# A change to a kernel

A Trainium2 kernel in Tile. Each change is traced through the code before it is run; then its result is given, and at the end why.

## The inputs

The reference program's inputs, by name, type and shape:

~~~text
x: float32 [8, 512, 2048]
ctx_4096: float32 [8, 512, 2048]
mask_Bx1x4096_ff1: float32 [8, 1, 2048]
g_xattn: float32 [1]
g_ffn: float32 [1]
L0_xattn_Wq: float32 [256, 512]
L0_xattn_bq: float32 [256]
L0_xattn_Wk: float32 [256, 512]
L0_xattn_bk: float32 [256]
L0_xattn_Wv: float32 [256, 512]
L0_xattn_bv: float32 [256]
L0_xattn_Wo: float32 [512, 256]
L0_xattn_bo: float32 [512]
L0_ffn_router_weight: float32 [64, 2048]
L0_ffn_router_bias: float32 [64]
L0_ffn_expert_bias: float32 [64, 2048]
~~~

## The kernel

This version passes the check below. Parts that the changes do not touch are left out, as marked.

~~~python
import math
from contextlib import ExitStack
import concourse.bass as bass
import concourse.tile as tile
from concourse import mybir
from concourse.masks import make_identity
from concourse._compat import with_exitstack
F32 = mybir.dt.float32
BF16 = mybir.dt.bfloat16
AF = mybir.ActivationFunctionType
ALU = mybir.AluOpType
AX = mybir.AxisListType
PSUM = bass.MemoryType.PSUM
P = 128
EPS = 1e-5
NEG = -1e9
def bf16_terms(value, n):
    import ml_dtypes
    terms = []
    for _ in range(n):
# ... lines 21 to 46 left out
):
    nc = tc.nc
    B, D, S = x.shape
    DK = wqT.shape[1]
    E = eb.shape[0]
    H = 8
    DH = DK // H
    W = P
    NM = D // P
    NE = DK // P
    HR = P // DH
    CW = 512
    NCH = S // CW
    NPP = 2
    HW = NPP * W
    NH = CW // HW
    NK = S // P
    KC = CW // P
    NC = B * NCH
    NG = NC * NH
    SPB = NCH * NH
    SW = 512
    scale = 1.0 / math.sqrt(DH)
    const = ctx.enter_context(tc.tile_pool(name="const", bufs=1))
    work = ctx.enter_context(tc.tile_pool(name="work", bufs=2))
    small = ctx.enter_context(tc.tile_pool(name="small", bufs=2))
    ps_sc = ctx.enter_context(tc.tile_pool(name="ps_sc", bufs=1, space=PSUM))
    ps_tr = ctx.enter_context(tc.tile_pool(name="ps_tr", bufs=2, space=PSUM))
    ps_mm = ctx.enter_context(tc.tile_pool(name="ps_mm", bufs=2, space=PSUM))
    ctx.enter_context(tc.manual_schedule())
    def columns(ch):
        return slice((ch % NCH) * CW, (ch % NCH + 1) * CW)
    def rows_of(t, b, cs):
        return t[b, :, cs].rearrange("(m p) s -> p m s", p=P)
    raw, xn, cxs, mks, xr = {}, {}, {}, {}, {}
    def load_raw(b, i):
        m, j = i // (S // SW), i % (S // SW)
        t = work.tile([P, SW], F32, tag="raw", name=f"raw_{b}_{i}")
        nc.sync.dma_start(t, x[b, m * P : (m + 1) * P, j * SW : (j + 1) * SW])
        raw[b, i] = t
    def load_xn(ch):
        t = work.tile([P, NM, CW], F32, tag="xn", name=f"xn_{ch}")
        nc.sync.dma_start(t, rows_of(x, ch // NCH, columns(ch)))
        xn[ch] = t
    def load_cx(ch, h, queue=nc.sync):
        t = work.tile([P, NM, HW], F32, tag="cx", name=f"cx_{ch}_{h}")
        s0 = (ch % NCH) * CW + h * HW
        queue.dma_start(t, rows_of(c, ch // NCH, slice(s0, s0 + HW)))
        cxs[ch, h] = t
    def load_mask(ch):
        t = work.tile([P, CW], F32, tag="mk", name=f"mk_{ch}", bufs=3)
        nc.sync.dma_start(t, masks[ch // NCH, :, columns(ch)].to_broadcast([P, CW]))
        mks[ch] = t
    def load_xr(ch, queue=nc.sync):
        t = work.tile([P, NM, CW], F32, tag="xr", name=f"xr_{ch}", bufs=6)
        queue.dma_start(t, rows_of(x, ch // NCH, columns(ch)))
        xr[ch] = t
# ... lines 104 to 106 left out
    wo_sb = const.tile([P, NE, D], F32, name="wo_sb")
    rw_sb = const.tile([P, NK, E], F32, name="rw_sb")
    eb_sb = const.tile([2 * E, S], F32, name="eb_sb")
    bv_sb = const.tile([P, DK], F32, name="bv_sb")
    rb_sb = const.tile([P, E], F32, name="rb_sb")
# ... lines 112 to 115 left out
    for j in range(NCH):
        xr[j] = work.tile([P, NM, CW], F32, tag="xr", name=f"xr_{j}", bufs=6)
    def load_first_x(m):
        for j in range(NCH):
            queue_ = nc.sync if j < NCH // 2 else nc.scalar
# ... lines 121 to 140 left out
    def load_later_weights():
        nc.sync.dma_start(wo_sb, woT.rearrange("(t p) d -> p t d", p=P))
        nc.sync.dma_start(rw_sb, rwT.rearrange("(k p) e -> p k e", p=P))
        for i in range(2):
            nc.sync.dma_start(eb_sb[i * E : (i + 1) * E, :], eb)
    ident = const.tile([P, P], F32, name="ident")
    make_identity(nc, ident)
    ident2 = const.tile([P, E], F32, name="ident2")
    for i in range(2):
        nc.vector.tensor_copy(
            ident2[i * E : (i + 1) * E, :], ident[i * E : (i + 1) * E, i * E : (i + 1) * E]
# ... lines 152 to 158 left out
    d1, d2 = slice(0, NM // 2), slice(NM // 2, NM)
# ... lines 160 to 162 left out
    def weight_sums():
        nc.gpsimd.tensor_tensor(ws1, w21, w22, ALU.add)
# ... lines 165 to 171 left out
    tgates = const.tile([P, 2], F32, name="tgates")
    rwsum = const.tile([P, E], F32, name="rwsum")
    spare = const.tile([P, 1], F32, name="spare")
    def table_of_exps():
        nc.scalar.activation(spare, half[:, 0:1], AF.Exp)
    st1, ln1, st2, lns, nmrs = {}, {}, {}, {}, {}
    def aggregate(st, n, name, m0=0, m1=NM):
        if name not in lns:
            lns[name] = (
                small.tile([P, NM, 2], F32, tag="mv", name=f"mv{name}", bufs=4),
                small.tile([P, NM], F32, tag="var", name=f"v{name}"),
                small.tile([P, NM], F32, tag="rstd", name=f"rs{name}", bufs=4),
                small.tile([P, NM], F32, tag="newton", name=f"y{name}"),
                small.tile([P, NM], F32, tag="nmean", name=f"nmean{name}", bufs=4),
            )
        mv, v, r = lns[name][:3]
        ms = slice(m0, m1)
        for m in range(m0, m1):
            nc.vector.bn_aggr(mv[:, m, :], st[:, m, :n, :])
        nc.vector.tensor_scalar(v[:, ms], mv[:, ms, 1], EPS, None, ALU.add)
        nc.gpsimd.tensor_tensor(r[:, ms], v[:, ms], half[:, ms], ALU.pow)
    def refine(name, m0=0, m1=NM):
        mv, v, r, y, nmean = lns[name]
        ms = slice(m0, m1)
        nc.vector.tensor_tensor(y[:, ms], r[:, ms], r[:, ms], ALU.mult)
        nc.vector.tensor_tensor(y[:, ms], y[:, ms], v[:, ms], ALU.mult)
        nc.vector.tensor_scalar(y[:, ms], y[:, ms], -0.5, 1.5, ALU.mult, ALU.add)
        nc.vector.tensor_tensor(r[:, ms], r[:, ms], y[:, ms], ALU.mult)
        nc.vector.tensor_scalar(nmean[:, ms], mv[:, ms, 0], -1.0, None, ALU.mult)
        if m1 == NM:
            del lns[name]
        return nmean, r
    def statistics(b, m, piece, x_):
        if b not in st1:
            st1[b] = small.tile([P, NM, S // 512, 6], F32, tag="st1", name=f"st1_{b}")
        nc.vector.bn_stats(st1[b][:, m, piece, :], x_)
    def stats_x(b, i):
        per = S // SW
        m, j = i // per, i % per
        t = raw.pop((b, i))
        for k in range(SW // 512):
            statistics(b, m, j * (SW // 512) + k, t[:, k * 512 : (k + 1) * 512])
    def norm(ch, ms=range(NM), engines=None):
        nmean, rs = ln1[ch // NCH]
        if ch // NCH not in nmrs and not engines:
            nmr = small.tile([P, NM], F32, tag="nmr", name=f"nmr_{ch}")
            nc.vector.tensor_tensor(nmr, nmean, rs, ALU.mult)
            nmrs[ch // NCH] = nmr
        source = xr[ch] if ch < NCH else xn[ch]
        if ch not in xn:
            xn[ch] = work.tile([P, NM, CW], F32, tag="xn", name=f"xn_{ch}")
        for m in ms:
            e = engines[m % 2] if engines else nc.scalar
            if e is nc.scalar:
                e.activation(
                    xn[ch][:, m, :], source[:, m, :], AF.Identity,
                    bias=nmrs[ch // NCH][:, m : m + 1], scale=rs[:, m : m + 1],
                )
                continue
            e.tensor_scalar(
                xn[ch][:, m, :], source[:, m, :], nmean[:, m : m + 1], rs[:, m : m + 1],
                ALU.add, ALU.mult,
            )
    xts = {}
    c1, c2 = slice(0, CW // 2), slice(CW // 2, CW)
    def sums_of_x(ch, k):
        b11, b12 = xn[ch][:, d1, c1], xn[ch][:, d1, c2]
        b21, b22 = xn[ch][:, d2, c1], xn[ch][:, d2, c2]
        if k == 0:
            xts[ch] = work.tile([P, 3, NM // 2, CW // 2], F32, tag="xt", name=f"xt_{ch}", bufs=1)
        t2, t3, t4 = (xts[ch][:, i, :, :] for i in range(3))
        if k == 0:
            nc.gpsimd.tensor_tensor(t3, b22, b12, ALU.subtract)
        elif k == 1:
            nc.gpsimd.tensor_tensor(t2, t3, b11, ALU.add)
        else:
            nc.gpsimd.tensor_tensor(b12, b12, b11, ALU.subtract)
            nc.gpsimd.tensor_tensor(t4, t2, b21, ALU.subtract)
    qss, kss, vTs, m01s, mnegs = {}, {}, {}, {}, {}
    def mask(ch):
        m01 = work.tile([P, CW], F32, tag="m01", name=f"m01_{ch}", bufs=1)
        nc.vector.tensor_scalar(m01, mks[ch], 0.0, scale, ALU.is_gt, ALU.mult)
        mneg = work.tile([P, CW], BF16, tag="mneg", name=f"mneg_{ch}")
        nc.vector.tensor_scalar(mneg, m01, 0.0, None, ALU.is_equal)
        m01s[ch], mnegs[ch] = m01, mneg
    def new_queries_and_keys(ch):
        qss[ch] = work.tile([P, NE, CW], F32, tag="qs", name=f"qs_{ch}")
        kss[ch] = work.tile([P, NE, CW], F32, tag="ks", name=f"ks_{ch}")
    late = []
    def product(shape, name, r=None):
        if late:
            late.append(late.pop(0))
            r = late[0]
        if r is not None:
            return ps_sc.tile(shape, F32, tag=f"sc{r}", name=name)
        return ps_mm.tile(shape, F32, tag="mm", name=name)
    def first_queries_and_keys():
        new_queries_and_keys(0)
        parts = [(w, e, product([P, CW], f"pf_{i}_{e}", NE * i + e))
                 for i, w in enumerate((wq_sb, wk_sb)) for e in range(NE)]
        for m0 in range(0, NM, 2):
            for i, (w, e, pt) in enumerate(parts):
                for m in (m0, m0 + 1):
                    nc.tensor.matmul(
                        pt, w[:, m, e * P : (e + 1) * P], xn[0][:, m, :],
# ... lines 277 to 280 left out
                if i < NE:
                    nc.scalar.activation(
                        qss[0][:, e, :], pt, AF.Identity, bias=bq_sb[:, e : e + 1]
                    )
                else:
                    nc.vector.scalar_tensor_tensor(
                        kss[0][:, e, :], pt, bk_sb[:, e : e + 1], m01s[0], ALU.add, ALU.mult
                    )
            yield
    def queries_and_keys(ch, e, between):
        if e == 0:
            new_queries_and_keys(ch)
        es = slice(e * P, (e + 1) * P)
        x_, t_ = xn[ch], xts[ch]
        q, k = qss[ch][:, e, :], kss[ch][:, e, :]
        bq_, bk_ = bq_sb[:, e : e + 1], bk_sb[:, e : e + 1]
        s1, s5, u2, u4 = (
            work.tile([P, CW // 2], F32, tag=t, name=f"{t}_{ch}_{e}", bufs=1)
            for t in ("s1", "s5", "u2", "u4")
        )
        banks = [product([P, 2, CW // 2], f"qk_{ch}_{e}_0")]
        def block(i, w_, xb):
            out_ = banks[i // 2][:, i % 2, :]
            for j in range(NM // 2):
                nc.tensor.matmul(
                    out_, w_[:, j, es], xb[:, j, :], start=(j == 0), stop=(j == NM // 2 - 1)
                )
            return out_
        p1 = block(0, w11, x_[:, d1, c1])
# ... lines 310 to 322 stand in the diff
        u3 = work.tile([P, CW // 2], F32, tag="s1", name=f"u3_{ch}_{e}", bufs=1)
# ... lines 324 to 330 stand in the diff
        nc.vector.tensor_tensor(k, k, m01s[ch], ALU.mult)
    pvs = {}
    def values(ch, h, i, r=None):
        if (ch, h) not in pvs:
            pvs[ch, h] = product([P, NPP, DK], f"pv_{ch}_{h}", r)
        cx, pv = cxs[ch, h], pvs[ch, h]
        for m in range(NM):
            nc.tensor.matmul(
                pv[:, i, :], cx[:, m, i * W : (i + 1) * W], wv_sb[:, m, :],
                start=(m == 0), stop=(m == NM - 1),
            )
    def values_out(ch, h):
        pv = pvs.pop((ch, h))
        del cxs[ch, h]
        vT = work.tile([P, NPP, DK], F32, tag="vT", name=f"vT_{ch}_{h}", bufs=4)
        nc.vector.tensor_tensor(vT, pv, bv_sb[:, None, :].to_broadcast([P, NPP, DK]), ALU.add)
# ... lines 347 to 349 left out
    e1, e2 = slice(0, P), slice(P, DK)
    v11, v12, v21, v22 = wv_sb[:, d1, e1], wv_sb[:, d1, e2], wv_sb[:, d2, e1], wv_sb[:, d2, e2]
    def sums_of_wv():
        nc.gpsimd.tensor_tensor(wt3, v22, v12, ALU.subtract)
        nc.gpsimd.tensor_tensor(v12, v12, v11, ALU.subtract)
        nc.gpsimd.tensor_tensor(wt2, v22, v12, ALU.subtract)
        nc.gpsimd.tensor_tensor(wt4, v21, wt2, ALU.subtract)
        nc.vector.tensor_tensor(bv_sb[:, e2], bv_sb[:, e2], bv_sb[:, e1], ALU.subtract)
    css = {}
    def sums_of_c(ch):
        a11, a21, a22 = cxs[ch, 0][:, d1, :], cxs[ch, 1][:, d1, :], cxs[ch, 1][:, d2, :]
        t1, t2 = css[ch] = [
            work.tile([P, NM // 2, HW], F32, tag=f"cs{i}", name=f"cs{i}_{ch}", bufs=1)
            for i in (1, 2)
        ]
        nc.gpsimd.tensor_tensor(t1, a21, a22, ALU.add)
        nc.gpsimd.tensor_tensor(t2, t1, a11, ALU.subtract)
        nc.gpsimd.tensor_tensor(a21, a11, a21, ALU.subtract)
    def values_by_seven(ch, between, banks=range(4)):
        banks = list(banks)
        c0, c1_ = cxs[ch, 0], cxs[ch, 1]
        t1, t2 = css.pop(ch)
        vt = []
        for h in range(NH):
            vTs[ch, h] = work.tile([P, NPP, DK], F32, tag="vT", name=f"vT_{ch}_{h}", bufs=4)
            vt.append(vTs[ch, h])
        s1, s5, u2, u4 = (
            work.tile([P, NPP, P], F32, tag=t, name=f"v{t}_{ch}", bufs=1)
            for t in ("s1", "s5", "u2", "u4")
        )
        def pair(*ops):
            pv = product([P, len(ops), NPP, P], f"pv_{ch}_{len(banks)}", banks.pop(0))
            for n, (a, w_) in enumerate(ops):
# ... lines 383 to 391 left out
        nc.vector.tensor_tensor(s1, p1, bias[0], ALU.add)
        nc.vector.tensor_tensor(u2, p6, s1, ALU.add)
        nc.gpsimd.tensor_tensor(t2, c0[:, d2, :], t2, ALU.subtract)
        between(0)
        p2, p5 = pair((c0[:, d2, :], v21), (t1, v12))
        nc.vector.tensor_tensor(vt[0][:, :, e1], p2, s1, ALU.add)
        nc.vector.tensor_tensor(s5, p5, bias[1], ALU.add)
        nc.gpsimd.tensor_tensor(u4, u2, s5, ALU.add)
        between(1)
        p7, p3 = pair((c1_[:, d1, :], wt3), (t2, v22))
        u3 = work.tile([P, NPP, P], F32, tag="s1", name=f"vu3_{ch}", bufs=1)
        nc.vector.tensor_tensor(u3, p7, u2, ALU.add)
        nc.vector.tensor_tensor(vt[0][:, :, e2], p3, u4, ALU.add)
        nc.gpsimd.tensor_tensor(vt[1][:, :, e2], u3, s5, ALU.add)
        between(2)
        (p4,) = pair((c1_[:, d2, :], wt4))
        nc.vector.tensor_tensor(vt[1][:, :, e1], p4, u3, ALU.add)
        del cxs[ch, 0], cxs[ch, 1]
    pairs = {}
    def scores(g):
        ch, h = g // NH, g % NH
        sc = [ps_sc.tile([P, NPP, NE, W], F32, tag=f"sc{r}", name=f"sc_{g}_{r}") for r in range(HR)]
        rows = [slice(r * DH, (r + 1) * DH) for r in range(HR)]
# ... lines 415 to 421 left out
        for i in range(NPP):
            ws = slice(h * HW + i * W, h * HW + (i + 1) * W)
# ... lines 424 to 429 left out
        nmx = small.tile([P, HR, NPP, NE], F32, tag="nmx", name=f"nmx_{g}")
        at = [work.tile([P, H, W], F32, tag="at", name=f"at_{g}_{i}", bufs=4) for i in range(NPP)]
        rsum = small.tile([P, NPP, H], F32, tag="rsum", name=f"rsum_{g}")
        pairs[g] = {"sc": sc, "nmx": nmx, "at": at, "rsum": rsum, "atT": {}}
    def maxima(g, rs):
        p = pairs[g]
        for r in rs:
            nc.vector.tensor_reduce(p["nmx"][:, r, :, :], p["sc"][r], AX.X, ALU.max, negate=True)
    def exps(g, q):
        p = pairs[g]
        i = q // 2
        for r in (2 * (q % 2), 2 * (q % 2) + 1):
            for e in range(NE):
                h = e * HR + r
                nc.scalar.activation(
                    p["at"][i][:, h, :], p["sc"][r][:, i, e, :], AF.Exp,
                    bias=p["nmx"][:, r, i, e : e + 1], accum_out=p["rsum"][:, i, h : h + 1],
                )
    def divide(g, i, engine=None):
        p = pairs[g]
        rs = p["rsum"][:, i, :]
        nc.vector.reciprocal(rs, rs)
        (engine or nc.gpsimd).tensor_tensor(
            p["at"][i], p["at"][i], rs[:, :, None].to_broadcast([P, H, W]), ALU.mult
        )
    os_ = {}
    def turn(g, k):
        p = pairs[g]
        i, e = k // NE, k % NE
        if e == 0:
            p["atT"][i] = work.tile([P, H, W], F32, tag="atT", name=f"atT_{g}_{i}")
        pt = ps_tr.tile([P, HR, W], F32, tag="tr", name=f"pt_{g}_{k}")
        for r in range(HR):
            nc.tensor.transpose(pt[:, r, :], p["at"][i][:, e * HR + r, :], ident)
        p["pt"] = pt
    def turned(g, k):
        p = pairs[g]
        i, e = k // NE, k % NE
        nc.scalar.copy(p["atT"][i][:, e * HR : (e + 1) * HR, :], p.pop("pt"))
    def weigh(g):
        p = pairs[g]
        ch, hf = g // NH, g % NH
        if late:
            pa = product([P, NE, NPP, W], f"pa_{g}")
        else:
            pa = ps_tr.tile([P, NE, NPP, W], F32, tag="tr", name=f"pa_{g}")
        for i in range(NPP):
            for h in range(H):
                e, r = h // HR, h % HR
                nc.tensor.matmul(
                    pa[r * DH : (r + 1) * DH, e, i, :], vTs[ch, hf][:, i, h * DH : (h + 1) * DH],
                    p["atT"][i][:, h, :], start=True, stop=True,
                )
        p["pa"] = pa
    def weighed(g):
        ch, hf = g // NH, g % NH
        if hf == 0:
            tag, bufs = ("o", 1) if ch < NC - 1 else ("cx", 2)
            os_[ch] = work.tile([P, NE, CW], F32, tag=tag, name=f"o_{ch}", bufs=bufs)
        nc.scalar.copy(
            os_[ch][:, :, hf * HW : (hf + 1) * HW],
            pairs[g]["pa"].rearrange("p e i w -> p e (i w)"),
        )
        del pairs[g], vTs[ch, hf]
    x1T, lgT, pos, pls = {}, {}, {}, {}
    whole = slice(0, CW)
    halves = [slice(i * HW, (i + 1) * HW) for i in range(NH)]
# ... lines 497 to 503 stand in the diff
                po[:, cs], wo_sb[:, e, m * P : (m + 1) * P], os_[ch][:, e, cs],
# ... lines 505 to 511 stand in the diff
        (engine or nc.gpsimd).tensor_tensor(xc, t[:, cs], xc, ALU.add)
    st2n = {}
    def statistics2(ch, m, cs=whole):
        b = ch // NCH
        if b not in st2:
            st2[b] = small.tile([P, NM, NCH + 1, 6], F32, tag="st2", name=f"st2_{b}")
        n = st2n.get((b, m), 0)
        st2n[b, m] = n + 1
        nc.vector.bn_stats(st2[b][:, m, n, :], xr[ch][:, m, cs])
    def turn_x(ch, k):
        px = ps_tr.tile([P, NM, P], F32, tag="tr", name=f"px_{ch}_{k}")
        for m in range(NM):
            nc.tensor.transpose(px[:, m, :], xr[ch][:, m, k * P : (k + 1) * P], ident)
        t = work.tile([P, NM, P], F32, tag="x1T", name=f"x1T_{ch}_{k}", bufs=4)
        nc.scalar.copy(t, px)
        x1T[ch, k] = t
    def logits(ch):
        pl = product([P, D], f"pl_{ch}")
        for k in range(KC):
            rows = slice((k % 2) * E, (k % 2 + 1) * E)
            nc.tensor.matmul(
                pl[rows, :], rw_sb[:, (ch % NCH) * KC + k, :],
                x1T.pop((ch, k)).rearrange("p m d -> p (m d)"),
                start=(k < 2), stop=(k >= KC - 2),
            )
        pls[ch] = pl
    def logits_out(ch):
        b = ch // NCH
        pl = pls.pop(ch)
        if ch % NCH == 0:
            lgT[b] = work.tile([P, D], F32, tag="lgT", name=f"lgT_{b}", bufs=1)
            nc.vector.tensor_copy(lgT[b], pl)
        else:
            nc.vector.tensor_tensor(lgT[b], pl, lgT[b], ALU.add)
    experts = {}
    def gather(b):
        pg = ps_tr.tile([P, NM, E], F32, tag="tr", name=f"pg_{b}")
        t = lgT.pop(b)
        for m in range(NM):
            nc.tensor.matmul(
                pg[:, m, :], t[:, m * P : (m + 1) * P], ident2, start=True, stop=True
# ... lines 553 to 559 stand in the diff
        for m in range(NM):
            nc.vector.scalar_tensor_tensor(
                lg[:, m, :], rwsum, nmean[:, m : m + 1], lg[:, m, :], ALU.mult, ALU.add
            )
        for m in range(NM):
            nc.vector.scalar_tensor_tensor(
                lg[:, m, :], lg[:, m, :], rs[:, m : m + 1], rb_sb, ALU.mult, ALU.add
            )
        nm = small.tile([P, NM], F32, tag="nm", name=f"nm_{b}")
        nc.vector.tensor_reduce(nm, lg, AX.X, ALU.max, negate=True)
        es = small.tile([P, NM], F32, tag="es", name=f"es_{b}")
        t.update(es=es, nm=nm)
    def choose_exps(b):
        t = experts[b]
        lg, es, nm = t["lg"], t["es"], t["nm"]
        for m in range(NM):
            nc.scalar.activation(
# ... lines 577 to 602 stand in the diff
        wT = small.tile([P, NM // 2, P], F32, tag="wT", name=f"wT_{b}", bufs=1)
        pw = product([P, NM // 2, P], f"pw_{b}", None if late else 1)
        for mp in range(NM // 2):
            nc.tensor.transpose(
                pw[:, mp, :], rest[:, 2 * mp : 2 * mp + 2, :].rearrange("p m e -> p (m e)"), ident
            )
        nc.scalar.copy(wT, pw)
        t["wT"] = wT
    def scale_x(b, k, rows=range(2), engine=None):
        t = experts[b]
        j, mp = k // 2, k % 2
        for i in rows:
            m = 2 * mp + i
            xc = xr[b * NCH + j][:, m, :]
            a, d = t["a"][:, m : m + 1], t["d"][:, m : m + 1]
            if engine is nc.scalar:
# ... lines 619 to 641 stand in the diff
        )
        if mp == 1:
            del xr[ch]
    def first_statistics(m0):
        for m in (m0, m0 + 1):
            for j in range(NCH):
                statistics(0, m, j, xr[j][:, m, :])
        aggregate(st1[0], S // 512, "1_0", m0, m0 + 2)
    projections = first_queries_and_keys()
    for i in range(NPP):
        values(0, 0, i)
    load_cx(1, 0)
    load_projections()
    for i in range(NPP):
        values(0, 1, i)
    load_cx(1, 1)
# ... lines 658 to 663 left out
    ln1[0] = refine("1_0", 0, 2)
    norm(0, (0, 1), [nc.vector, nc.gpsimd])
# ... lines 666 to 670 left out
    refine("1_0", 2, NM)
    norm(0, (2, 3), [nc.vector, nc.gpsimd] * 2)
    st1.pop(0)
    mask(0)
    norm(1, (0, 1), [nc.gpsimd] * 2)
    norm(1, (2, 3))
    for k in range(3):
        sums_of_x(1, k)
    next(projections)
    weight_sums_in_place()
    nc.scalar.activation(tgates, gates, AF.Tanh)
    nc.vector.tensor_scalar_mul(bo_sb, bo_sb, tgates[:, 0:1])
    load_mask(1)
    NPIECE = NM * S // SW
    queue = [(b, i) for b in range(1, B) for i in range(NPIECE)]
    for i in range(2):
        load_raw(*queue.pop(0))
    def router_sums():
        ones = work.tile([P, P], F32, tag="u4", name="ones", bufs=1)
        nc.vector.memset(ones, 1.0)
        pr = ps_tr.tile([P, E], F32, tag="tr", name="pr")
        for k in range(NK):
            nc.tensor.matmul(pr, ones, rw_sb[:, k, :], start=(k == 0), stop=(k == NK - 1))
        nc.scalar.copy(rwsum, pr)
    LAG = 12
    PER = NPIECE // SPB
    last = NC - 1
    pieces_left = [(b, i) for b in range(1, B) for i in range(NPIECE)]
    for g in range(NG - NH):
        ch, h = g // NH, g % NH
        even = h == 0
        nxt = ch + 1
        g1 = g - 1 if g >= 1 else None
        g2 = g - 2 if g >= 2 else None
        n_pieces = [2, 2, 4, 4, 4][g] if g < 5 else PER
        pieces = [pieces_left.pop(0) for _ in range(n_pieces) if pieces_left]
        mb, mk = (g - LAG) // SPB, (g - LAG) % SPB
        steps = [mk] if mb >= 0 else []
        xch = ch - 2 if ch >= 2 else None
        pch = ch - 1 if not even and ch >= 1 else None
# ... lines 711 to 716 stand in the diff
                turned(g1, k)
# ... lines 718 to 724 stand in the diff
                    load_raw(*queue.pop(0))
            del pieces[:n]
        if even:
            if nxt > 1:
                load_mask(nxt)
            if nxt < last and nxt + 1 >= NCH:
                load_xn(nxt + 1)
            if NCH <= ch - 1:
                load_xr(ch - 1)
        elif nxt >= 2:
            for i in range(NH):
                load_cx(nxt, i)
        scores(g)
        if g2 is not None:
            weigh(g2)
# ... lines 740 to 987 stand in the diff
    "L0_xattn_Wq", "L0_xattn_bq", "L0_xattn_Wk", "L0_xattn_bk", "L0_xattn_Wv", "L0_xattn_bv",
    "L0_xattn_Wo", "L0_xattn_bo",
    "L0_ffn_router_weight", "L0_ffn_router_bias", "L0_ffn_expert_bias",
]
_OUT = ((8, 512, 2048), "float32")
def kernel(**inputs):
    import numpy as np
    import concourse.bacc as bacc
    from concourse.bass_utils import run_bass_kernel_spmd
    nc = bacc.Bacc("TRN2", target_bir_lowering=False, num_devices=1)
    arrays, args = {}, []
    for name in _INS:
        a = np.asarray(inputs[name])
        a = np.ascontiguousarray(a.T if name in _TRANSPOSED else a)
        arrays[f"in_{name}"] = a
        args.append(
# ... lines 1004 to 1013 left out
~~~

## The check

Each version is built for the chip and then run in the instruction-level simulator with its race detector on. The run must end, and the outputs must be finite and agree with the reference within bounds. A version can fail by a data race, a semaphore race, a deadlock, NaN or inf, wrong values, a read of memory that it has not written, or a refusal by the build. The simulator fills memory that was never written with NaN and refuses most reads of bytes that still belong to an earlier tile. Tile gives a tile its slot at its first write; tiles of one tag take their slots in the order in which the code first writes them, while other ready work may be reordered; a deadlock over slots is found when the kernel is built. The race detector takes semaphore waits and drains, with what follows from them, as order. Queue order serves between TensorE's matmuls and transposes, except in the row-tile case below; on another engine it does not order a compute instruction's write after an earlier compute instruction's read, whatever the distance. It also counts as data races, when nothing orders them, two engines on one PSUM bank and 32-partition quadrant, reads included; two matmuls from different row tiles of one tiling mode into one bank and quadrant; and two Pool instructions in which different Q7 cores both read or both write the same 16 partitions, the cores being counted from each operand's start partition. A wait on an engine's compute instruction covers its earlier compute instructions. Most reads of SBUF or PSUM bytes last written under another tensor's name are refused, padding included.

## Change 1, to the kernel above

~~~diff
--- before.py
+++ after.py
@@ -310,13 +310,14 @@
         p6 = block(1, ws2, t_[:, 0, :, :])
         nc.vector.tensor_copy(s1, p1)
         nc.vector.tensor_tensor(u2, p6, s1, ALU.add)
+        between(0)
         banks.append(product([P, 2, CW // 2], f"qk_{ch}_{e}_1"))
         p2 = block(2, w12, x_[:, d2, c1])
         p5 = block(3, ws1, x_[:, d1, c2])
         nc.vector.scalar_tensor_tensor(k[:, c1], p2, bk_, s1, ALU.add, ALU.add)
         nc.vector.tensor_copy(s5, p5)
         nc.gpsimd.tensor_tensor(u4, u2, s5, ALU.add)
-        between(0)
+        between(1)
         banks.append(product([P, 2, CW // 2], f"qk_{ch}_{e}_2"))
         p7 = block(4, w21, t_[:, 1, :, :])
         p3 = block(5, ws4, x_[:, d2, c2])
@@ -324,7 +325,7 @@
         nc.vector.scalar_tensor_tensor(u3, p7, bq_, u2, ALU.add, ALU.add)
         nc.gpsimd.tensor_tensor(q[:, c2], u3, s5, ALU.add)
         nc.vector.scalar_tensor_tensor(k[:, c2], p3, bk_, u4, ALU.add, ALU.add)
-        between(1)
+        between(2)
         banks.append(product([P, 2, CW // 2], f"qk_{ch}_{e}_3"))
         p4 = block(6, w22, t_[:, 2, :, :])
         nc.vector.tensor_tensor(q[:, c1], p4, u3, ALU.add)
@@ -497,7 +498,7 @@
     def gelu(ch, cs=whole):
         o = os_[ch][:, :, cs]
         nc.scalar.activation(o, o, AF.Gelu)
-    def attend(ch, m, cs=whole, r=None, engine=None):
+    def attend(ch, m, cs=whole, r=None, engine=None, tag=("x1T", 4)):
         po = product([P, CW], f"po_{ch}_{m}_{cs.start}", r)
         for e in range(NE):
             nc.tensor.matmul(
@@ -505,7 +506,7 @@
                 start=(e == 0), stop=(e == NE - 1),
             )
         xc = xr[ch][:, m, cs]
-        t = work.tile([P, CW], F32, tag="x1T", name=f"t_{ch}_{m}_{cs.start}", bufs=4)
+        t = work.tile([P, CW], F32, tag=tag[0], name=f"t_{ch}_{m}_{cs.start}", bufs=tag[1])
         nc.vector.scalar_tensor_tensor(
             t[:, cs], po[:, cs], bo_sb[:, m : m + 1], mks[ch][:, cs], ALU.add, ALU.mult
         )
@@ -553,7 +554,7 @@
             )
         lg = small.tile([P, NM, E], F32, tag="lg", name=f"lg_{b}", bufs=1)
         nc.scalar.copy(lg, pg)
-        experts[b]["lg"] = lg
+        experts.setdefault(b, {})["lg"] = lg
     def choose(b):
         t = experts[b]
         lg, rs, nmean = t["lg"], t["rs"], t["nmean"]
@@ -577,26 +578,33 @@
                 lg[:, m, :], lg[:, m, :], AF.Exp, bias=nm[:, m : m + 1],
                 accum_out=es[:, m : m + 1],
             )
-    def select(b):
+    def select_eight(b):
         t = experts[b]
         lg, es = t["lg"], t["es"]
         nc.vector.reciprocal(es, es)
         nc.vector.tensor_tensor(lg, lg, es[:, :, None].to_broadcast([P, NM, E]), ALU.mult)
         top = small.tile([P, NM, 8], F32, tag="top", name=f"top_{b}")
-        rest = small.tile([P, NM, E], F32, tag="rest", name=f"rest_{b}", bufs=1)
         for m in range(NM):
             nc.vector.max(top[:, m, :], lg[:, m, :])
+        t["top"] = top
+    def select_rest(b):
+        t = experts[b]
+        lg, top = t["lg"], t["top"]
+        rest = small.tile([P, NM, E], F32, tag="rest", name=f"rest_{b}", bufs=1)
         for m in range(NM):
             nc.vector.match_replace(rest[:, m, :], top[:, m, :], lg[:, m, :], 0.0)
         nc.vector.tensor_tensor(rest, lg, rest, ALU.subtract)
+        t["rest"] = rest
+    def select_shares(b):
+        t = experts[b]
         a = small.tile([P, NM], F32, tag="xa", name=f"xa_{b}")
         d = small.tile([P, NM], F32, tag="xd", name=f"xd_{b}")
-        nc.vector.tensor_reduce(a, top, AX.X, ALU.add)
+        nc.vector.tensor_reduce(a, t["top"], AX.X, ALU.add)
         nc.vector.tensor_tensor(a, a, t["rs"], ALU.mult)
         nc.vector.tensor_scalar_mul(a, a, tgates[:, 1:2])
         nc.vector.tensor_tensor(d, a, t["nmean"], ALU.mult)
         nc.vector.tensor_scalar(a, a, 1.0, None, ALU.add)
-        t.update(a=a, d=d, rest=rest)
+        t.update(a=a, d=d)
     def turn_weights(b):
         t = experts[b]
         rest = t.pop("rest")
@@ -619,23 +627,26 @@
                 nc.scalar.activation(xc, xc, AF.Identity, bias=d, scale=a)
             else:
                 (engine or nc.gpsimd).tensor_scalar(xc, xc, a, d, ALU.mult, ALU.add)
-    def mix(b, k, engines=(nc.vector,) * 2):
+    held = {}
+    def mix(b, k, hold=False):
         t = experts[b]
         j, mp = k // 2, k % 2
-        ch, js = b * NCH + j, slice(j * CW, (j + 1) * CW)
+        js = slice(j * CW, (j + 1) * CW)
         pb = []
         for i in range(2):
             rows = slice(i * E, (i + 1) * E)
             pt = product([P, CW], f"pb_{b}_{k}_{i}")
             nc.tensor.matmul(pt, t["wT"][rows, mp, :], eb_sb[rows, js], start=True, stop=True)
             pb.append(pt)
-        for i in range(2):
+        held[b, k] = pb
+        if not hold:
+            added(b, k)
+    def added(b, k):
+        j, mp = k // 2, k % 2
+        ch = b * NCH + j
+        for i, pt in enumerate(held.pop((b, k))):
             xc = xr[ch][:, 2 * mp + i, :]
-            add = pb[i]
-            if engines[i] is nc.gpsimd:
-                add = work.tile([P, CW], F32, tag="x1T", name=f"pbs_{b}_{k}", bufs=4)
-                nc.scalar.copy(add, pb[i])
-            engines[i].tensor_tensor(xc, add, xc, ALU.add)
+            nc.vector.tensor_tensor(xc, pt, xc, ALU.add)
         nc.sync.dma_start(
             rows_of(out, b, columns(ch))[:, 2 * mp : 2 * mp + 2, :],
             xr[ch][:, 2 * mp : 2 * mp + 2, :],
@@ -711,6 +722,8 @@
         vch = ch if even and ch >= 2 else None
         b4 = ch // NCH - 1
         fin = g % SPB if b4 >= 0 else None
+        b1 = b4 + 2 if not even and g % SPB == 5 and b4 + 2 < B else None
+        nch = nxt + 1 if nxt < last else None
         def turn_(k):
             if g1 is not None:
                 turn(g1, k)
@@ -718,7 +731,7 @@
         def turn_x_(k):
             if xch is not None:
                 turn_x(xch, k)
-        def read_x(n):
+        def read_x(n=1):
             for b, i in pieces[:n]:
                 stats_x(b, i)
                 if queue:
@@ -740,248 +753,243 @@
             weighed(g2)
         maxima(g, (0, 1))
         maxima(g, (2, 3))
-        if len(pieces) > PER:
-            read_x(len(pieces) - PER)
+        read_x(max(0, len(pieces) - PER))
         exps(g, 0)
         if even:
             turn_(0)
-            turn_(1)
             exps(g, 1)
             exps(g, 2)
-            if vch is not None:
-                sums_of_c(vch)
-            if fin != 4:
-                for k in steps:
-                    scale_x(mb, k)
+            if fin == 4:
+                select_eight(b4)
         else:
             exps(g, 1)
             if xch is not None:
                 logits(xch)
                 logits_out(xch)
-                if fin != 3:
-                    for m in range(NM):
-                        statistics2(xch, m)
+                statistics2(xch, 0)
+            for k in steps:
+                scale_x(mb, k)
+            divide(g, 0)
+            if xch is not None:
+                for m in range(1, NM):
+                    statistics2(xch, m)
             turn_(0)
             exps(g, 2)
             exps(g, 3)
-            if fin == 5 and b4 + 2 < B:
-                aggregate(st1.pop(b4 + 2), S // 512, f"1_{b4 + 2}")
-            if g == 5:
-                aggregate(st1.pop(1), S // 512, "1_1")
-            for k in steps:
-                scale_x(mb, k)
-            divide(g, 0)
+            if fin == 3:
+                aggregate(st2.pop(b4), NCH, f"2_{b4}")
+            if b1 is not None:
+                aggregate(st1.pop(b1), S // 512, f"1_{b1}")
         def between(i):
-            if even and i == 0:
-                turn_x_(0)
-                exps(g, 3)
-                mask(nxt)
-            elif even:
-                turn_x_(1)
-            elif i == 0:
+            if even:
+                if i == 0:
+                    turn_(1)
+                    divide(g, 0)
+                    if fin == 4:
+                        select_rest(b4)
+                elif i == 1:
+                    turn_x_(0)
+                    exps(g, 3)
+                    mask(nxt)
+                    if fin == 4:
+                        select_shares(b4)
+                elif i == 2:
+                    turn_x_(1)
+                    divide(g, 1)
+            elif i == 1:
                 turn_(1)
                 if fin == 3:
                     gather(b4)
                 if pch is not None:
                     gelu(pch)
-            else:
+                divide(g, 1)
+            elif i == 2:
                 turn_(2)
+                if fin == 3:
+                    nmean, rs = refine(f"2_{b4}")
+                    experts[b4].update(nmean=nmean, rs=rs)
+                if b1 is not None:
+                    ln1[b1] = refine(f"1_{b1}")
         queries_and_keys(nxt, h, between)
-        if even:
-            divide(g, 0)
-        if fin == 5 and b4 + 2 < B:
-            ln1[b4 + 2] = refine(f"1_{b4 + 2}")
-        if g == 5:
-            ln1[1] = refine("1_1")
-        if fin == 3:
-            choose(b4)
-        if not even:
-            divide(g, 1)
-            if nxt < last:
-                if (nxt + 1) % NCH == 0:
-                    norm(nxt + 1)
-                sums_of_x(nxt + 1, 0)
-        if fin == 4:
-            select(b4)
         if even:
             def between_values(i):
                 if i == 0:
                     turn_(2)
-                    if nxt < last and (nxt + 1) % NCH:
-                        norm(nxt + 1, (0, 1))
+                    if nch is not None and nch % NCH:
+                        norm(nch, (0, 1))
                 elif i == 1:
                     turn_x_(2)
+                    if fin == 4:
+                        turn_weights(b4)
+                    for k in steps:
+                        scale_x(mb, k)
                 else:
                     turn_x_(3)
+                if i < 2:
+                    read_x()
             if vch is not None:
                 values_by_seven(vch, between_values)
             else:
                 for i in range(3):
                     between_values(i)
-            divide(g, 1)
-            if fin == 2:
-                for m in range(NM):
-                    statistics2(xch, m)
-                aggregate(st2.pop(b4), NCH, f"2_{b4}")
-            if fin == 4:
-                turn_weights(b4)
             turn_(3)
-            if nxt < last and (nxt + 1) % NCH:
-                norm(nxt + 1, (2, 3))
-            read_x(len(pieces))
-            if fin == 4:
-                for k in steps:
-                    scale_x(mb, k)
-            if fin == 2:
-                nmean, rs = refine(f"2_{b4}")
-                experts[b4] = {"nmean": nmean, "rs": rs}
+            if nch is not None and nch % NCH:
+                norm(nch, (2, 3))
+            for k in steps:
+                mix(mb, k)
         else:
             turn_(3)
             if pch is not None:
                 table_of_exps()
             if fin == 3:
+                choose(b4)
                 choose_exps(b4)
             if g == 1:
                 for i in range(NPP):
                     values(1, 1, i, 0)
                 values_out(1, 1)
+            if nch is not None:
+                if nch % NCH == 0:
+                    norm(nch)
+                for i in range(3):
+                    sums_of_x(nch, i)
+            if nxt >= 2:
+                sums_of_c(nxt)
+            if g == 1:
+                router_sums()
+                nc.gpsimd.tensor_scalar_mul(wo_sb, wo_sb, tgates[:, 0:1])
+            if g == 3:
+                nc.gpsimd.tensor_scalar_mul(eb_sb, eb_sb, tgates[:, 1:2])
+                sums_of_wv()
+            for k in steps:
+                mix(mb, k)
+            if pch is not None:
+                for m in range(NM):
+                    attend(pch, m, r=m if m < 2 else None)
+                    read_x()
+                del os_[pch], mks[pch]
             read_x(len(pieces))
-            if nxt < last:
-                sums_of_x(nxt + 1, 1)
-                sums_of_x(nxt + 1, 2)
-        if g == 1:
-            router_sums()
-            nc.gpsimd.tensor_scalar_mul(wo_sb, wo_sb, tgates[:, 0:1])
-        if g == 3:
-            nc.gpsimd.tensor_scalar_mul(eb_sb, eb_sb, tgates[:, 1:2])
-            sums_of_wv()
-        for k in steps:
-            mix(mb, k)
-        if pch is not None:
-            for m in range(NM):
-                attend(pch, m, r=m if m < 2 else None)
-            del os_[pch], mks[pch]
     z, b, h0 = last, B - 1, NG - NH
+    g = h0 + 1
     load_xr(z - 1)
-    for k in (2, 3):
-        scale_x(b - 1, k)
-    sums_of_c(z)
     scores(h0)
     weigh(h0 - 2)
     weighed(h0 - 2)
     maxima(h0, (0, 1))
     maxima(h0, (2, 3))
+    for k in (2, 3):
+        scale_x(b - 1, k)
     exps(h0, 0)
-    for k in (0, 1):
-        turn(h0 - 1, k)
-        turned(h0 - 1, k)
+    turn(h0 - 1, 0)
+    turned(h0 - 1, 0)
     exps(h0, 1)
     exps(h0, 2)
-    turn_x(z - 2, 0)
-    mix(b - 1, 2)
-    turn_x(z - 2, 1)
-    mix(b - 1, 3)
-    load_xr(z)
-    divide(h0, 0)
-    exps(h0, 3)
-    for k in (2, 3):
-        turn(h0 - 1, k)
-        turned(h0 - 1, k)
-        turn_x(z - 2, k)
-    def at_half(i):
-        if i != 1:
-            return
-        g = h0 + 1
-        scores(g)
-        weigh(g - 2)
-        weighed(g - 2)
-        maxima(g, (0, 1))
-        maxima(g, (2, 3))
-        exps(g, 0)
-        exps(g, 1)
-    values_by_seven(z, at_half, banks=[None] * 4)
-    g = h0 + 1
-    divide(h0, 1)
+    def between_last(i):
+        if i == 0:
+            turn(h0 - 1, 1)
+            turned(h0 - 1, 1)
+            turn_x(z - 2, 0)
+            exps(h0, 3)
+            mix(b - 1, 2)
+            divide(h0, 0)
+        elif i == 1:
+            for k in (2, 3):
+                turn(h0 - 1, k)
+                turned(h0 - 1, k)
+            mix(b - 1, 3)
+            load_xr(z)
+            divide(h0, 1)
+            scores(g)
+            weigh(g - 2)
+            weighed(g - 2)
+            maxima(g, (0, 1))
+            maxima(g, (2, 3))
+            gelu(z - 1)
+        else:
+            turn_x(z - 2, 1)
+    values_by_seven(z, between_last, banks=[None] * 4)
+    turn_x(z - 2, 2)
+    table_of_exps()
+    exps(g, 0)
+    turn_x(z - 2, 3)
+    for m in (0, 1):
+        attend(z - 1, m, tag=("raw", 2))
+    turn(g - 1, 0)
+    turned(g - 1, 0)
+    exps(g, 1)
+    divide(g, 0)
+    turn(g - 1, 1)
+    turned(g - 1, 1)
     logits(z - 2)
     logits_out(z - 2)
-    for k in (0, 1):
-        turn(g - 1, k)
-        turned(g - 1, k)
     exps(g, 2)
-    divide(g, 0)
-    for k in (2, 3):
-        turn(g - 1, k)
-        turned(g - 1, k)
+    for m in (2, 3):
+        attend(z - 1, m, tag=("raw", 2))
+    turn(g - 1, 2)
+    turned(g - 1, 2)
     exps(g, 3)
-    gelu(z - 1)
-    divide(g, 1, nc.vector)
+    turn(g - 1, 3)
+    turned(g - 1, 3)
     weigh(g - 1)
     weighed(g - 1)
-    for m in range(NM):
-        statistics2(z - 2, m)
+    divide(g, 1, nc.vector)
     late += [0, 1, 2, 3, None, None]
-    for k in (0, 1):
+    for k in range(KC):
+        turn_x(z - 1, k)
         turn(g, k)
         turned(g, k)
-    for m in (0, 1):
-        attend(z - 1, m)
-    for k in (2, 3):
-        turn(g, k)
-        turned(g, k)
+        statistics2(z - 2, k)
     weigh(g)
     weighed(g)
     gelu(z)
-    for m in (2, 3):
-        attend(z - 1, m)
     table_of_exps()
-    attend(z, 0, engine=nc.vector)
-    attend(z, 1, engine=nc.vector)
-    for m in range(NM):
-        statistics2(z - 1, m)
-    for k in (0, 1):
-        turn_x(z - 1, k)
-    attend(z, 2, engine=nc.vector)
-    for k in (2, 3):
-        turn_x(z - 1, k)
-    attend(z, 3, engine=nc.vector)
+    logits(z - 1)
+    logits_out(z - 1)
+    for k in (4, 5, 6, 7):
+        scale_x(b - 1, k)
     xz = work.tile([P, KC, NM, P], F32, tag="xn", name="xz")
     def turn_last(m):
         px = ps_tr.tile([P, KC, P], F32, tag="tr", name=f"px_{z}_m{m}")
         for k in range(KC):
             nc.tensor.transpose(px[:, k, :], xr[z][:, m, k * P : (k + 1) * P], ident)
         nc.scalar.copy(xz[:, :, m, :], px)
-    for m in (0, 1):
-        turn_last(m)
-        statistics2(z, m)
-    logits(z - 1)
-    logits_out(z - 1)
-    for m in (2, 3):
-        turn_last(m)
-        statistics2(z, m)
+        if m < NM - 1:
+            statistics2(z, m)
+    for m in range(NM):
+        attend(z, m, engine=nc.vector, tag=("raw", 2))
+        statistics2(z - 1, m)
+        if m >= 2:
+            turn_last(m - 2)
+    turn_last(2)
+    turn_last(3)
+    mix(b - 1, 4, hold=True)
+    statistics2(z, 3)
+    aggregate(st2.pop(b), NCH, f"2_{b}")
     for k in range(KC):
         x1T[z, k] = xz[:, k, :, :]
-    aggregate(st2.pop(b), NCH, f"2_{b}")
     logits(z)
     logits_out(z)
-    for k in (4, 5, 6, 7):
-        scale_x(b - 1, k)
     nmean, rs = refine(f"2_{b}")
     experts[b] = {"nmean": nmean, "rs": rs}
+    mix(b - 1, 5, hold=True)
     gather(b)
+    added(b - 1, 4)
     choose(b)
-    for k in (4, 5):
-        mix(b - 1, k)
     choose_exps(b)
-    select(b)
-    for k in (6, 7):
-        mix(b - 1, k)
+    added(b - 1, 5)
+    mix(b - 1, 6, hold=True)
+    mix(b - 1, 7, hold=True)
+    select_eight(b)
+    select_rest(b)
     turn_weights(b)
-    by_vector, by_gpsimd = ((0, 0),), ((1, 0), (2, 0), (3, 0), (4, 0), (5, 0), (6, 0))
+    select_shares(b)
     for k in range(2 * NCH):
-        for i in range(2):
-            scale_x(b, k, (i,), nc.vector if (k, i) in by_vector
-                    else nc.gpsimd if (k, i) in by_gpsimd else nc.scalar)
-        mix(b, k, (nc.vector, nc.gpsimd if 2 <= k <= 5 else nc.vector))
+        scale_x(b, k, (0,), nc.scalar)
+        scale_x(b, k, (1,))
+    added(b - 1, 6)
+    added(b - 1, 7)
+    for k in range(2 * NCH):
+        mix(b, k)
 _TRANSPOSED = ["L0_xattn_Wq", "L0_xattn_Wk", "L0_xattn_Wv", "L0_xattn_Wo", "L0_ffn_router_weight"]
 _INS = [
     "x", "ctx_4096", "mask_Bx1x4096_ff1", "g_xattn", "g_ffn",
~~~

### Trace

1. Hunks in order.
 - `queries_and_keys`: one more callback; `between(0..2)` now follow p1/p6, p2/p5 and p7/p3 (tags s1, s5, u2, u4, mm).
 - `attend`: the tag of `t` is a parameter, default `("x1T", 4)`.
 - `gather`: `setdefault`.
 - `select` is split into `select_eight`, `select_rest`, `select_shares`.
 - `mix` can hold its two PSUM tiles; `added` does the add and the store. The gpsimd path with `pbs` goes.
 - Loop: `b1`, `nch`, `read_x(n=1)`, and a reordering of divide, scale_x, statistics2, aggregate, refine, sums_of_c, norm, mix and attend.
 - Tail: `between_last`, attend(z-1) with tag raw, holds, new order of the last batch.

2. Constants: `e2 = slice(P, DK)` with H=8 and HR in [P, HR, W] banks gives DK=256, DH=32, NE=2, HR=4. D=512 and S=2048 give NM=4, NCH=4, NC=32, NG=64, SPB=8, NPIECE=16, PER=2. The loop runs g=0..61; the tail has z=31, b=7, h0=62, g=63.

3. Does an early `between(0)` upset the single-buffer tags? At that point s1 and u2 are written. The callbacks take ps_tr, at, atT, x1T, m01, mneg and small tiles, none of s1/s5/u2/u4. `mask(nxt)` moves from the first to the second callback at even g; its first reader in this call is `nc.vector.tensor_tensor(k, k, m01s[ch], ALU.mult)` at the end, after `between(2)`. This closes.

4. Is every divide after its exps and before its turns? Even g: exps 0, 1, 2, then `divide(g, 0)` in between(0); exps 3 in between(1), `divide(g, 1)` in between(2). Odd g: exps 0, 1, divide 0, exps 2, 3, divide 1 in between(1). `turn_` reads pairs[g-1], all divided. at has 4 slots: at_g_0 takes the slot of at_{g-2}_0, whose turns ended in g-1. atT_{g-1}_0 follows `weigh(g2)`. Even g still calls turns 0, 1, 2, 3 once each.

5. Expert chain. At g=11 (fin 3, b4=0, xch=3): logits_out(3), statistics2 for m=0 then 1..3, `aggregate(st2.pop(0), NCH, ...)`. Each m has n=4 entries from chunks 0..3 (g=5, 7, 9, 11), so `:n` reads only written ones. between(1): gather creates experts[0] through setdefault. between(2): refine and update. Then choose reads lg, rs, nmean, all present, and choose_exps follows.
 At g=12: select_eight, select_rest in between(0), select_shares in between(1), turn_weights in between_values(1), then `scale_x(0, 0)`, whose a and d exist, and `mix(0, 0)` with wT. vch=6 there, so the callbacks run.

6. turn_weights now sits inside values_by_seven and takes tag sc1. The values banks are sc0, sc1, sc2, sc3 in turn. At between(1) the sc1 pair (p2, p5) has both vector reads issued; pw waits for them, and they wait for nothing later on PE. No cycle.

7. sums_of_c moves to the odd g before. At g=3, nxt=2: load_cx(2, 0..1) is written earlier in the same trip, and css[2] is popped at g=4. cs1/cs2 have one slot; values of chunk ch ended at even g, before sums_of_c(ch+1). g=61 covers nxt=31, so the tail has css[31] despite the removed line. sums_of_wv stays at g=3, after `values(1, 1, ...)` at g=1 and before the first values_by_seven.

8. Statistics of x. Even g reads len-2 pieces and then one in each of callbacks 0 and 1; n_pieces is 2 or 4, so nothing is dropped. Odd g ends with `read_x(len(pieces))`. Batch 1 ends at g=4 (16 pieces); b1=1 at g=5. Batch 2 ends at g=12; b1=2 at g=13. Batch 7 ends at g=52; b1=7 at g=53. ln1[b1] is set in between(2), before `norm(nch)` with nch=4 at g=5. The xt slot is retaken after qk(nxt, 1), so sums_of_x(nch) waits on PE reads already issued.

9. xr has 6 slots. Chunk ch-6 is stored at odd ch, and load_xr(ch-1) at even ch needs chunk ch-7 gone, which it is. Tail: xr_30 takes the slot of 24, stored at g=61. xr_31 comes in between_last(1), after mix(6, 2) and mix(6, 3) have dropped chunk 25. Live: 26..31, six.

10. exps(62, 2), and exps(62, 3) in between_last(0), free sc0..3 before scores(63) in between_last(1); the values use mm there. Do mix(6, 2)'s two mm tiles collide with pv? p1 and p6 are both read before the callback, so its bank can be released. Turns of 61 (k=0..3) precede weigh(61), then gelu(30). exps(63, 0) follows those turns, freeing at_61. os_31 takes tag cx after values_by_seven(31) has finished with both cx tiles; size 2·512 equals 4·256.

11. Could x1T deadlock? x1T_29_0..3 fill all four slots until logits(29), and attend(30, 0..1) comes between. Its `t` uses tag raw, [P, 512] F32 like raw, bufs 2, and the last raw piece was read by g=52. The third t waits for the gpsimd add of the first, queued earlier. x1T_30 tiles follow logits(29). No cycle.

12. Rotation of `late` (rotate, then take the head): pa_63→1, pl_30→2, attend(31)→3, mm, mm, 0; mix 4→1, 2; pl_31→3; mix 5→mm, mm; mix 6→0, 1; mix 7→2, 3; pw→mm. Held tiles: mix 6's sc1 needs added(6, 4), written before it; mix 7's sc2 likewise, and sc3 needs logits_out(31), before it. pw needs added(6, 5), before it. mix(7, 0) takes mm and then 0, after added(6, 6). Every PE wait for one of these banks points to a vector or scalar read already ahead in its own queue.

13. Row tiles: mix's two K=64 matmuls go to two distinct tiles, so two banks. A later user of either bank waits for the vector read, which itself follows the matmul. No row-tile conflict in a bank.

14. st2 of batch 7: chunk 28 at g=61, 29 in the KC loop, 30 beside attend(31, m), 31 in turn_last or explicitly for m=3. That is four entries per m, and aggregate comes after. wT_7 (one slot) is copied after mix(6, 7) matmuls are queued. select_shares(7) precedes the scalar and gpsimd scale_x(7). lgT[7] is complete before gather(7).

15. New operands: `nc.vector.tensor_tensor(xc, pt, xc, ALU.add)` has one PSUM and one SBUF input, which the Trainium skill's PSUM page permits; no gpsimd operation gained a PSUM operand. SBUF gains no tag. Weighing: no fault is found. The riskiest new access is the held mix tiles under `late`, closed by `added(b - 1, 4)` before `mix(b - 1, 6, hold=True)`; next is tag raw, closed by the pieces ending at g=52. The forecast is a pass, with some doubt left by the omitted lines.

Verdict before the run: it passes the check (chance of passing: 87 in 100).

### Result

The version passed the check. It also gave the right result on a Trainium2 chip.

## Why change 1 passed

A near version deadlocked:

~~~text
DeadlockException: Deadlock detected!
Tile t_30_0_0_14127 (needed by I-14128, InstTensorScalarPtr from kernel.py::510) is waiting for a slot of tag 'x1T' of pool 'work' (bufs=4); all of that tag's slots are held by x1T_29_0_13977, x1T_29_1_14097, x1T_29_2_14110, x1T_29_3_14122.
Tile pl_29_14155 (needed by I-14156, InstMatmult from kernel.py::533) is waiting for a slot of tag 'mm' of pool 'ps_mm' (bufs=2); all of that tag's slots are held by po_30_0_0_14124, po_30_1_0_14130.
If the tiles on a line above must be live at the same time, raise bufs= for their tag or give some of them another tag.
  line 1018, in kernel: with tile.TileContext(nc) as tc:
~~~

From that version to this one:

~~~diff
--- before.py
+++ after.py
@@ -914,5 +914,5 @@
     turn_x(z - 2, 3)
     for m in (0, 1):
-        attend(z - 1, m)
+        attend(z - 1, m, tag=("raw", 2))
     turn(g - 1, 0)
     turned(g - 1, 0)
@@ -925,5 +925,5 @@
     exps(g, 2)
     for m in (2, 3):
-        attend(z - 1, m)
+        attend(z - 1, m, tag=("raw", 2))
     turn(g - 1, 2)
     turned(g - 1, 2)
~~~

The easiest place to break is the tail, between `turn_x(z - 2, 3)` and `logits(z - 2)`. The four `x1T_29` tiles fill tag x1T (four slots) and stay live until the matmuls of `logits(29)`. `attend(z - 1, m)` for m 0 and 1 runs in between. Its `po` tiles come from `product` while `late` is empty, so both take tag mm, which has two slots. `logits` then needs an mm slot for `pl_29`.

The near version kept `t` on x1T. Its message shows `t_30_0_0` waiting on `x1T_29_0` to `x1T_29_3`, and `pl_29` waiting on `po_30_0_0` and `po_30_1_0`. `po_30_0` is freed only by the vector instruction that writes `t_30_0_0`; the x1T tiles are freed only by matmuls that write `pl_29`. That is a cycle.

`attend(z - 1, m, tag=("raw", 2))` gives the two `t` tiles slots of another tag. Its last pieces are read at g=52: 16 pieces through g=4, then 96 at two a trip. Both `po` are read, mm frees, and `logits(29)` proceeds. The deciding rule is the message's: a tile waits until a slot of its tag is free. The same tag for m 2 and 3, after `logits`, is not in the reported cycle.

The trace in hindsight. The forecast was right. Step 11 decided it: it put `attend(30, 0..1)` between the four x1T tiles and `logits(29)`, and found raw free. It did not write out the mm half of the cycle. Step 9 is false in "Chunk ch-6 is stored at odd ch": `mix` completes a chunk at odd g, for every ch from 6 on; chunk 0 is stored at g=13, where ch=6. Its "`load_xr(ch-1)` at even ch" is false in the same way: the call stands under `if even`, so it is made at even g, for every ch from 5 on. Its slot count still holds. The recounts of g=52, the `late` rotation and the four `st2` entries agree with the code. Step 2's DK=256 is inferred from printed slices and bank shapes. The pass settles the doubt about omitted lines for this build and simulator run; the chip's right result is a separate finding.

To carry over. When work is moved between the filling of a tag and the instruction that drains it, list the slots the moved work takes in SBUF and in PSUM, and check that the draining instruction needs none that the moved work still holds.
